# A change to a kernel

A Trainium2 kernel in Tile. Each change is traced through the code before it is run; then its result is given, and at the end why.

## The inputs

From the reference program:

~~~python
kernel_name = 'mk_seq_postln_d1_jaxref_r4_4c2e28'
~~~

The reference program's inputs, by name, type and shape:

~~~text
L0_attn_X: float32 [4, 2048, 256]
L0_attn_Wq: float32 [256, 256]
L0_attn_bq: float32 [256]
L0_attn_Wk: float32 [256, 256]
L0_attn_bk: float32 [256]
L0_attn_Wv: float32 [256, 256]
L0_attn_bv: float32 [256]
L0_ffn_router_w: float32 [256, 16]
L0_ffn_router_bias: float32 [16]
L0_ffn_expert_gate_w: float32 [15, 256, 128]
L0_ffn_expert_up_w: float32 [15, 256, 128]
L0_ffn_expert_down_w: float32 [15, 128, 256]
L0_ffn_conv_w: float32 [128, 256, 3]
L0_ffn_shared_up_w: float32 [256, 128]
L0_ffn_shared_down_w: float32 [128, 256]
~~~

## The kernel

This version passes the check below. Parts that the changes do not touch are left out, as marked.

~~~python
from contextlib import ExitStack
import concourse.bass as bass
import concourse.tile as tile
from concourse import mybir
from concourse.bass import ds
from concourse.masks import make_identity
from concourse._compat import with_exitstack
F32 = mybir.dt.float32
I32 = mybir.dt.int32
U32 = mybir.dt.uint32
AF = mybir.ActivationFunctionType
ALU = mybir.AluOpType
AX = mybir.AxisListType
PSUM = bass.MemoryType.PSUM
DRAM = bass.MemoryType.DRAM
P = 128
B, L, D = 4, 2048, 256
H, HD = 16, 16
BLK = 32
NB = L // BLK
NSEL = 256
NT = B * L
E, NI = 16, 128
TB = 512
# ... lines 25 to 31 left out
def constants(nc, pool):
    c = {}
    ident = pool.tile([P, P], F32, tag="ident", name="ident")
# ... lines 35 to 79 left out
        for row, value in pairs:
# ... lines 81 to 91 left out
    pick = pool.tile([P, P], F32, tag="pick", name="pick")
    turn = pool.tile([P, P], F32, tag="turn", name="turn")
    for a in range(2):
        half = slice(64 * a, 64 * a + 64)
# ... lines 96 to 113 left out
    c.update(ident=ident, perm=perm, j64=j64, base=base, modd=modd, meven=meven, iota=iota, eps=eps)
    return c
def project_any(tc, c, x, weights, tables, sums):
    nc = tc.nc
    ident = c["ident"]
    with ExitStack() as st:
        wp = st.enter_context(tc.tile_pool(name="a_w", bufs=1))
        p2 = st.enter_context(tc.tile_pool(name="a_2", bufs=3))
        p6 = st.enter_context(tc.tile_pool(name="a_6", bufs=6))
        ps_t = st.enter_context(tc.tile_pool(name="a_pt", bufs=3, space=PSUM))
        ps_p = st.enter_context(tc.tile_pool(name="a_pp", bufs=4, space=PSUM))
        wT, bs = [], []
        for i, (w, b) in enumerate(weights):
# ... lines 127 to 130 left out
            pt = ps_t.tile([P, 2, D], F32, tag="pt", name=f"ptw{i}")
# ... lines 132 to 140 left out
        for ch in range(NCHUNK):
# ... lines 142 to 146 left out
            for kc in range(2):
                pt = ps_t.tile([P, TB], F32, tag="pt", name=f"pt{ch}_{kc}")
# ... lines 149 to 179 left out
def select_any(tc, c, sums, nd, keep):
    nc = tc.nc
    ident, iota = c["ident"], c["iota"]
    qsum, ksum, vsum = sums
    with ExitStack() as st:
        p1 = st.enter_context(tc.tile_pool(name="b_1", bufs=1))
        p2 = st.enter_context(tc.tile_pool(name="b_2", bufs=2))
# ... lines 187 to 189 left out
        for half in range(2):
# ... lines 191 to 243 left out
        at = p1.tile([P, NSEL], U32, tag="at", name="at")
# ... lines 245 to 269 left out
        first = edge[:, 0:NSEL]
# ... lines 271 to 285 left out
        nc.vector.tensor_copy(keep["rows"], codeT[:, 0:2, :, :])
# ... lines 287 to 299 left out
        for par in range(2):
            half = slice(par * 64, par * 64 + 64)
# ... lines 302 to 328 left out
        for g4 in range(8):
# ... lines 330 to 334 left out
            lt = p2.tile([NB, 512], F32, tag="lt", name=f"lt{g4}")
            nc.scalar.copy(lt, pl[0:NB, :])
            for i in range(4):
                n = 4 * g4 + i
                cc, oc, b = n // 8, (n // 4) % 2, n % 4
# ... lines 340 to 349 left out
def attend_any(tc, c, tables, keep, att):
# ... lines 351 to 354 left out
    with ExitStack() as st:
        pg = st.enter_context(tc.tile_pool(name="c_g", bufs=3))
        p1 = st.enter_context(tc.tile_pool(name="c_1", bufs=1))
        p2 = st.enter_context(tc.tile_pool(name="c_2", bufs=2))
        ps_ = st.enter_context(tc.tile_pool(name="c_s", bufs=5))
        psS = st.enter_context(tc.tile_pool(name="c_ps", bufs=1, space=PSUM))
# ... lines 361 to 369 left out
        def scores(g, tp, s):
# ... lines 371 to 397 left out
            pS = psS.tile([P, 4, 512], F32, tag="pS", name=f"pS{g}_{tp}")
# ... lines 399 to 419 left out
            s["tiles"].append((sb, vt))
        def maxima(g, s):
# ... lines 422 to 431 left out
            mt = p2.tile([P, 8, 33], F32, tag="mt", name=f"mt{g}")
# ... lines 433 to 436 left out
        def values(g, tp, s):
            sb, vt = s["tiles"][tp]
            nc.vector.tensor_tensor(
                sb, sb, bcast(s["m"][:, 64 * tp : 64 * tp + 64], 32), op=ALU.subtract
            )
            for u in range(2):
                t = 2 * tp + u
                pr = sb[:, 32 * u : 32 * u + 32, :]
                nc.scalar.activation(pr, pr, AF.Exp, scale=0.25)
                pT = p2.tile([P, 32, 32], F32, tag="pT", name=f"pT{g}_{t}")
                nc.vector.transpose(
                    pT.rearrange("p s q -> p (s q)"), pr.rearrange("p s k -> p (s k)")
                )
                v = vbd[u]
                for j in range(4):
                    rows = slice(32 * j, 32 * j + 32)
                    nc.gpsimd.tensor_copy(v[rows, :, j, 0:HD], vt[rows, u])
                pO = psO.tile([P, 2, 512], F32, tag="pO", name=f"pO{g}_{t}")
                for n in range(32):
                    x, y = n % 4, n // 4
                    nc.tensor.matmul(
                        pO[32 * x : 32 * x + 32, y // 4, (y % 4) * 68 : (y % 4) * 68 + 68],
                        lhsT=pT[:, n, :],
                        rhs=v[:, n].rearrange("p j d -> p (j d)"),
                        start=True,
                        stop=True,
                    )
                ob = p2.tile([P, 32, 17], F32, tag="ob", name=f"ob{g}_{t}")
                nc.scalar.copy(
                    ob.rearrange("p (a n) d -> p a (n d)", a=2), pO[:, :, 0:272]
                )
                nc.vector.transpose(s["o"][:, t], ob.rearrange("p n d -> p d n"))
        def combine(g, s):
# ... lines 470 to 488 left out
            mx = p2.tile([P, 2, 33], F32, tag="mx", name=f"mx{g}")
# ... lines 490 to 554 left out
        last = None
        for g in range(17):
            s = {"tiles": []}
# ... lines 558 to 568 left out
            last = s
NBAND = 3 * NB - 2
NOFF = NSEL - NBAND
OT = (4 * NOFF + 31) // 32
# ... lines 573 to 575 left out
KROWS, KFULL = 21, 22
def project(tc, c, pool, x, weights, dram, xsum):
    nc = tc.nc
    ident = c["ident"]
    out = {}
    with ExitStack() as st:
        wp = st.enter_context(tc.tile_pool(name="a_w", bufs=1))
        p2 = st.enter_context(tc.tile_pool(name="a_2", bufs=3))
        p6 = st.enter_context(tc.tile_pool(name="a_6", bufs=6))
        ps_t = st.enter_context(tc.tile_pool(name="a_pt", bufs=2, space=PSUM))
# ... lines 586 to 588 left out
        for i, (w, b) in enumerate(weights):
            wn = wp.tile([P, 2, D], F32, tag=f"wn{i}", name=f"wn{i}")
            nc.scalar.dma_start(out=wn, in_=w.rearrange("(o p) f -> p o f", p=P))
            pt = ps_t.tile([P, 2, D], F32, tag="pt", name=f"ptw{i}")
            for kc in range(2):
                for oc in range(2):
                    nc.tensor.transpose(
                        pt[:, kc, oc * P : (oc + 1) * P], wn[:, oc, kc * P : (kc + 1) * P], ident
                    )
            wt = pool.tile([P, 2, D], F32, tag=f"wt{i}", name=f"wt{i}")
            nc.vector.tensor_copy(wt, pt)
            wT.append(wt)
            bt = pool.tile([P, 2], F32, tag=f"bt{i}", name=f"bt{i}")
            nc.scalar.dma_start(out=bt, in_=b.rearrange("(o p) -> p o", p=P))
            bs.append(bt)
# ... lines 604 to 606 left out
        for i in range(3):
            vt = wp.tile([P, 4, H, 17], F32, tag=f"vt{i}", name=f"vt{i}")
            nc.gpsimd.memset(vt[:, :, :, 16:17], 1.0)
            vts.append(vt)
        for ch in range(NCHUNK):
# ... lines 612 to 615 left out
            for kc in range(2):
                pt = ps_t.tile([P, TB], F32, tag="pt", name=f"pt{ch}_{kc}")
                for j in range(4):
                    nc.tensor.transpose(
                        pt[:, j * P : (j + 1) * P], xt[:, j, kc * P : (kc + 1) * P], ident
                    )
                nc.scalar.copy(xT[:, kc, :], pt)
# ... lines 623 to 629 left out
            for i, (whole, tab) in enumerate((("qT", "tabq"), ("kT", "tabk"), (None, "tabv"))):
                for oc in range(2):
# ... lines 632 to 644 left out
                    else:
                        vb.append(pj)
# ... lines 647 to 654 left out
            for half in range(2):
                pv = ps_v.tile([P, 2, D], F32, tag="pv", name=f"pv{ch}_{half}")
                for jj in range(2):
                    j = 2 * half + jj
                    for oc in range(2):
                        nc.tensor.transpose(
                            pv[:, jj, oc * P : (oc + 1) * P], vb[oc][:, j * P : (j + 1) * P], ident
                        )
                nc.vector.tensor_copy(
                    vt[:, 2 * half : 2 * half + 2, :, 0:HD],
# ... lines 665 to 672 left out
def select(tc, c, wts, xsum, nd, dram, keep):
    nc = tc.nc
    ident = c["ident"]
    with ExitStack() as st:
        p1 = st.enter_context(tc.tile_pool(name="b_1", bufs=1))
        p2 = st.enter_context(tc.tile_pool(name="b_2", bufs=2))
        pst = st.enter_context(tc.tile_pool(name="b_ps", bufs=1, space=PSUM))
        psl = st.enter_context(tc.tile_pool(name="b_pl", bufs=2, space=PSUM))
        sums = []
        for i in range(2):
# ... lines 683 to 700 left out
            sums.append(sm)
        qsum, ksum = sums
        vh = p1.tile([NB, B, D], F32, tag="vh", name="vh")
        for half in range(2):
            pv = psl.tile([P, 512], F32, tag="pl", name=f"pvh{half}")
            for bb in range(2):
                b = 2 * half + bb
# ... lines 708 to 715 left out
            nc.vector.scalar_tensor_tensor(
                vh[:, 2 * half : 2 * half + 2, :],
# ... lines 718 to 724 left out
        for half in range(2):
            nc.gpsimd.iota(
                dist[half * 64 : half * 64 + 64, :], pattern=[[-1, NB]], base=0,
# ... lines 728 to 737 left out
        for par, m in enumerate((c["meven"], c["modd"])):
            q = p1.tile([P, 2, B * NB], F32, tag=f"qpar{par}", name=f"qpar{par}")
            nc.vector.tensor_scalar(q, qsum, m, None, op0=ALU.mult)
            qpar.append(q)
        low_ps = pst.tile([P, 4, 512], F32, tag="low", name="low_ps")
        low4 = low_ps.rearrange("p c (o b k) -> p c o b k", o=2, b=B)
        for par in range(2):
            for oc in range(2):
                for b in range(B):
                    for cc in range(4):
                        rows = slice(32 * cc, 32 * cc + 32)
                        nc.tensor.matmul(
                            low4[par * 64 : par * 64 + 64, cc, oc, b, :],
# ... lines 751 to 763 left out
        off = p1.tile([P, 32, NB], F32, tag="off", name="off")
        nc.vector.tensor_tensor(off, norm, rep(pen, 32), op=ALU.min)
        ndv = nd.rearrange("(b o c e) (q k) -> b o e q c k", b=B, o=2, c=4, k=NB)
        nview = off.rearrange("p (c o b) k -> p c o b k", c=4, o=2)
# ... lines 768 to 791 left out
        at = p1.tile([P, R8], U32, tag="at", name="at")
        for i in range(ROUNDS):
            e = slice(8 * i, 8 * i + 8)
            nc.vector.max(out=vals[:, 0, e], in_=lst)
            nc.vector.max_index(at[:, e], vals[:, 0, e], lst)
# ... lines 797 to 799 left out
        nc.vector.tensor_copy(pos[:, 0, :], at)
# ... lines 801 to 840 left out
        NS = OT * 32
# ... lines 842 to 871 left out
        first = edge[:, 0:NS]
        nc.vector.tensor_scalar(keep["pen"][:, 0, :], first, -BIG, None, op0=ALU.mult)
# ... lines 874 to 885 left out
        nc.vector.scalar_tensor_tensor(
            code[:, 3, :], hq, 1.0, first, op0=ALU.add, op1=ALU.mult
        )
        nc.vector.tensor_scalar(code[:, 3, :], code[:, 3, :], -1.0, None, op0=ALU.add)
        codeT = p1.tile([P, 4, OT, 32], F32, tag="codeT", name="codeT")
# ... lines 891 to 893 left out
        coded = p1.tile([P, 4, OT, B], F32, tag="coded", name="coded")
        for i in range(4):
            for n in range(4):
                k0 = (n - OT * i) % 4
                t0, m = (OT * i + k0) // 4, (OT - k0 + 3) // 4
# ... lines 899 to 901 left out
        nc.vector.tensor_copy(keep["rows"][:, 0:2], coded[:, 0:2])
        nc.vector.tensor_copy(keep["code"], coded[:, 2:4])
        pc = psl.tile([P, 512], F32, tag="pl", name="pc")
        nc.tensor.matmul(
            pc[:, 0 : OT * B], lhsT=c["turn"],
            rhs=coded[:, 1].rearrange("p t b -> p (t b)"), start=True, stop=True,
        )
        nc.vector.tensor_copy(
            keep["rows"][:, 2], pc[:, 0 : OT * B].rearrange("p (t b) -> p t b", b=B)
        )
        pth = psl.tile([P, 512], F32, tag="pl", name="pth")
        nc.tensor.transpose(pth[:, 0:P], thr1.to_broadcast([P, P]), ident)
        thr = p1.tile([P, 2, 2, 2, B], F32, tag="thr", name="thr")
        for par in range(2):
            half = slice(par * 64, par * 64 + 64)
            v = pth[half, 0:P].rearrange("p (j e b o l) -> p j e b o l", j=2, e=2, b=8, o=2)
            for lo in range(2):
                nc.vector.tensor_copy(
                    thr[half, lo], v[:, :, par, 0:B, :, lo].rearrange("p j b o -> p j o b")
# ... lines 921 to 934 left out
        for g4 in range(8):
            pl = psl.tile([P, 512], F32, tag="pl", name=f"pl{g4}")
            for i in range(4):
                nc.tensor.transpose(
                    pl[0:NB, i * P : (i + 1) * P], lowe[:, 4 * g4 + i, :], ident
                )
            lt = p2.tile([NB, 512], F32, tag="lt", name=f"lt{g4}")
            nc.scalar.copy(lt, pl[0:NB, :])
            for i in range(4):
                n = 4 * g4 + i
                cc, oc, b = n // 8, (n // 4) % 2, n % 4
                for par in range(2):
                    f = oc * P + (cc * 2 + par) * HD
# ... lines 948 to 956 left out
        for b in range(B):
            for o in range(2):
                for par in range(2):
                    for cc in range(4):
                        eng = nc.sync if par == 0 else nc.scalar
                        dst = dram["low"][b, 2 * o + cc // 2, :, :, 2 * (cc % 2) + par, :]
                        eng.dma_start(
                            out=dst.rearrange("c w x -> w c x"),
                            in_=lv[par * 64 : par * 64 + 64, b, cc, o],
                        )
# ... lines 967 to 972 stand in the diff
    GALL = 4 * B
    with ExitStack() as st:
        p1 = st.enter_context(tc.tile_pool(name="c_1", bufs=1))
        p2 = st.enter_context(tc.tile_pool(name="c_2", bufs=2))
        p3 = st.enter_context(tc.tile_pool(name="c_3", bufs=3))
        dp = st.enter_context(tc.tile_pool(name="c_d", bufs=1, space=DRAM))
        ps4 = st.enter_context(tc.tile_pool(name="c_p4", bufs=1, space=PSUM))
        ps2 = st.enter_context(tc.tile_pool(name="c_p2", bufs=1, space=PSUM))
        ps1 = st.enter_context(tc.tile_pool(name="c_p1", bufs=1, space=PSUM))
        NQ = 3
        qts, kts = [], []
        for i in range(NQ):
            qts.append(p1.tile([P, L], F32, tag=f"qt{i}", name=f"qt{i}"))
            kts.append(p1.tile([P, L + 64], F32, tag=f"kt{i}", name=f"kt{i}"))
# ... lines 987 to 1009 left out
        for i in range(NO):
# ... lines 1011 to 1014 left out
            qos.append(q)
            kbd.append(k)
        vbd = p1.tile([P, 32, 4, 17], F32, tag="vbd", name="vbd")
# ... lines 1018 to 1023 stand in the diff
            s = {"q": qts[g % NQ], "k": kts[g % NQ]}
            for j in range(4):
                f = ds(64 * i + HD * j, HD)
                nc.sync.dma_start(
                    out=s["q"][32 * j : 32 * j + HD, :], in_=dram["qT"][f, b * L : (b + 1) * L]
                )
                nc.sync.dma_start(
# ... lines 1031 to 1037 stand in the diff
            b, i = g // 4, g % 4
            src = dram["v"][b * L : (b + 1) * L, 68 * i : 68 * i + 68]
            inner = src[32 : 32 + 64 * (NG - 1), :].rearrange("(g p) f -> p g f", p=64)
            h = NG // 2
            parts = []
            for n in range(2):
# ... lines 1044 to 1055 left out
                parts.append(v)
            groups[g]["v"] = parts
        def row_max(g, u):
            s = groups[g]
            pa = ps4.tile([P, 4, 512], F32, tag="pa", name=f"pm{g}_{u}")
            for w in range(2):
                for n in range(4):
                    for j in range(4):
# ... lines 1064 to 1094 stand in the diff
            pa = ps4.tile([P, 4, 512], F32, tag="pa", name=f"ps{g}_{u}")
            for gg in range(4):
# ... lines 1097 to 1132 stand in the diff
                return
            b, t = k // OT, k % OT
            n = k % NO
            gt = p1.tile([P, 2, 512], F32, tag="gt", name=f"gt{k}")
            gv = p1.tile([P, 512], F32, tag="gv", name=f"gv{k}")
            scr = dp.tile([P, 2, 512], F32, tag=f"scr{k % 4}", name=f"scr{k}")
            for i in range(3):
                nc.gpsimd.indirect_dma_start(
                    out=gt[:, i, :] if i < 2 else gv,
                    out_offset=None,
                    in_=rows_of[i],
                    in_offset=bass.IndirectOffsetOnAxis(
                        ap=keep["rows"][:, i, t, b : b + 1], axis=0
                    ),
                )
            nc.sync.dma_start(out=scr, in_=gt)
            for j in range(4):
                for i in range(2):
                    src = scr[32 * j : 32 * j + 32, i, :].rearrange("s (d q) -> d s q", q=32)
                    rows = slice(32 * j, 32 * j + HD)
                    nc.sync.dma_start(
                        out=qos[n][rows] if i == 0 else kbd[n][rows, :, j % 2, :], in_=src
                    )
            tiles[k] = {"n": n, "gv": gv}
        def parts_of(t, i):
            own = [n for n in range(4) if (4 * t + n) // OT == i]
            a, z = own[0], own[-1] + 1
# ... lines 1160 to 1180 stand in the diff
            )
            e = p1.tile([P, 32, 32], F32, tag="eo", name=f"eo{k}")
            nc.vector.tensor_tensor(
                e, pa.rearrange("p a y e k -> p (a y e) k"), bcast(r2, 32), op=ALU.subtract
            )
            nc.scalar.activation(e, e, AF.Exp, scale=0.25)
            eT = p2.tile([P, 32, 32], F32, tag="eT", name=f"eT{k}")
            nc.vector.transpose(
                eT.rearrange("p n q -> p (n q)"), e.rearrange("p n k -> p (n k)")
            )
            d["e"] = eT
            vt = p1.tile([P, 32, HD], F32, tag="vt", name=f"vt{k}")
            nc.vector.transpose(
                vt.rearrange("p s d -> p d s"), d["gv"].rearrange("p (d k) -> p d k", k=32)
            )
            for xx in range(4):
                rows = slice(32 * xx, 32 * xx + 32)
                nc.gpsimd.tensor_copy(vbd[rows, :, xx, 0:HD], vt[rows])
# ... lines 1199 to 1231 stand in the diff
            NS = OT * 32
            rows = slice(32 * i, 32 * i + 32)
            r = lists[b][rows]
            pen = p1.tile([P, 2, NS], F32, tag="penb", name=f"pen{g}")
            for e in range(2):
                nc.vector.stream_shuffle(pen[rows, e, :], keep["pen"][rows, e, :], [b] * 32)
            m = p1.tile([P, 2, NS], F32, tag="mo", name=f"mo{g}")
            nc.vector.tensor_tensor_scan(
                m[rows, 0, :], pen[rows, 0, :], r, -BIG, ALU.add, ALU.max
            )
            nc.vector.tensor_tensor_scan(
                m[rows, 0, ::-1], pen[rows, 1, ::-1], m[rows, 0, ::-1], -BIG, ALU.add, ALU.max
            )
            nc.vector.tensor_tensor(m[rows, 1, :], r, m[rows, 0, :], op=ALU.subtract)
            nc.scalar.activation(m[rows, 1, :], m[rows, 1, :], AF.Exp, scale=0.25)
            ts = range(OT * i // 4, (OT * i + OT - 1) // 4 + 1)
            pt = ps1.tile([P, 512], F32, tag="pt", name=f"pw{g}")
            mT = p1.tile([P, 3, 2, 32], F32, tag="moT", name=f"moT{g}")
            s["mx"] = mT
            p4 = pt[:, 0:192].rearrange("p (t u q) -> p t u q", t=3, u=2)
            for k, t in enumerate(ts):
# ... lines 1253 to 1274 stand in the diff
                )
                hot = p1.tile([P, 2, 3, 256], F32, tag="hot", name=f"hot{g}")
                for u in range(2):
                    nc.vector.tensor_tensor(
                        hot[:, u], rep(c["byq"], 3), bcast(code[:, u], 256), op=ALU.is_equal
                    )
# ... lines 1281 to 1297 stand in the diff
            )
            if part == 2:
                s.pop("hot")
                none = p2.tile([P, 64], F32, tag="none", name=f"none{g}")
                nm = s["off"][:, 16].rearrange("p j w -> p (j w)")
                mx = s["off"][:, 17].rearrange("p j w -> p (j w)")
                nc.vector.tensor_scalar(none, nm, 0.5, -1e9, op0=ALU.is_lt, op1=ALU.mult)
                nc.vector.scalar_tensor_tensor(
                    mx, mx, 0.25, none, op0=ALU.mult, op1=ALU.add
                )
        def merge(g):
            b, i = g // 4, g % 4
            s = groups.pop(g)
            lt = p1.tile([P, 16, 4, 18], F32, tag="lt", name=f"lt{g}")
            for cc in range(4):
                nc.sync.dma_start(
                    out=lt[32 * cc : 32 * cc + 32].rearrange("p w j x -> p (w j x)"),
                    in_=dram["low"][b, i, cc].rearrange("w j x -> (w j x)").unsqueeze(0)
                    .to_broadcast([32, 16 * 4 * 18]),
                )
            ob = s["ob"]
            ot = s["off"].rearrange("p d j w -> p w j d")
            w = p2.tile([P, 3, 16, 4], F32, tag="w", name=f"w{g}")
# ... lines 1321 to 1327 stand in the diff
            parts = (mb, ot[:, :, :, 17], lt[:, :, :, 17])
            for k in range(3):
                nc.vector.tensor_tensor(w[:, k], parts[k], top, op=ALU.subtract)
            nc.scalar.activation(w, w, AF.Exp)
            for k, src in enumerate((ob, ot, lt)):
# ... lines 1333 to 1344 left out
            nc.vector.tensor_tensor(res, ob[:, :, :, 0:HD], bcast(w[:, 0], HD), op=ALU.mult)
            nc.gpsimd.tensor_tensor(tmp, tmp, oo, op=ALU.add)
            nc.vector.tensor_tensor(res, res, tmp, op=ALU.add)
            nc.sync.dma_start(
                out=att[b * L : (b + 1) * L, 64 * i : 64 * i + 64].rearrange(
                    "(w p) f -> p w f", p=P
# ... lines 1351 to 1404 stand in the diff
def normalise(nc, pool, eps, z, out, name):
    st = pool.tile([P, 4, 6], F32, tag="ln_st", name=f"ln_st{name}")
    mv = pool.tile([P, 4, 2], F32, tag="ln_mv", name=f"ln_mv{name}")
# ... lines 1408 to 1421 left out
SEGT = SEG // P
MAXT = (2 * SEG + NE * (P - 1)) // P
TRASH = MAXT * P
def experts(tc, c, x, att, w, xs, out):
    nc = tc.nc
    ident, iota, eps = c["ident"], c["iota"], c["eps"]
    rw, rb, gw, uw, dw, cw, su, sd = w
    with ExitStack() as st:
        wp = st.enter_context(tc.tile_pool(name="d_w", bufs=1))
        p1 = st.enter_context(tc.tile_pool(name="d_1", bufs=1))
        dp = st.enter_context(tc.tile_pool(name="d_d", bufs=1, space=DRAM))
        p2 = st.enter_context(tc.tile_pool(name="d_2", bufs=2))
        p3 = st.enter_context(tc.tile_pool(name="d_3", bufs=3))
        p4 = st.enter_context(tc.tile_pool(name="d_4", bufs=4))
        px = st.enter_context(tc.tile_pool(name="d_x", bufs=2))
        pg = st.enter_context(tc.tile_pool(name="d_g", bufs=6))
        ps_m = st.enter_context(tc.tile_pool(name="d_pm", bufs=2, space=PSUM))
# ... lines 1439 to 1448 left out
        before = wp.tile([P, P], F32, tag="before", name="before")
# ... lines 1450 to 1468 left out
        for k in range(2):
            pm = ps_m.tile([P, TB], F32, tag="pm", name=f"pmc{k}")
            for tap in range(3):
                nc.tensor.transpose(
                    pm[:, tap * P : tap * P + P], cwn[:, k * P : k * P + P, tap], ident
# ... lines 1474 to 1479 left out
        def route(s, ch, xT):
# ... lines 1481 to 1489 left out
            pr = p2.tile([P, 4, E], F32, tag="pr", name=f"pr{ch}")
# ... lines 1491 to 1493 left out
            nc.vector.tensor_tensor(pr, lg, bcast(sc[:, 0, :], E), op=ALU.subtract)
            nc.scalar.activation(pr, pr, AF.Exp)
            nc.vector.tensor_reduce(sc[:, 1, :], pr, axis=AX.X, op=ALU.add)
            nc.vector.reciprocal(sc[:, 1, :], sc[:, 1, :])
            nc.vector.tensor_tensor(pr, pr, bcast(sc[:, 1, :], E), op=ALU.mult)
            m8 = p2.tile([P, 4, 8], F32, tag="m8", name=f"m8_{ch}")
            i8 = p2.tile([P, 4, 8], U32, tag="i8", name=f"i8_{ch}")
            for j in range(4):
                nc.vector.max(out=m8[:, j, :], in_=pr[:, j, :])
                nc.vector.max_index(i8[:, j, :], m8[:, j, :], pr[:, j, :])
# ... lines 1504 to 1526 left out
        def dense(s, ch):
            nonlocal prev
# ... lines 1529 to 1532 left out
            at = p2.tile([P, 4, D], F32, tag="at", name=f"da{ch}")
            nc.sync.dma_start(out=at, in_=att[tok, :].rearrange("(j p) f -> p j f", p=P))
            nc.gpsimd.tensor_tensor(xt, xt, at, op=ALU.add)
# ... lines 1536 to 1543 left out
            for k in range(2):
                pm = ps_m.tile([P, TB], F32, tag="pm", name=f"pmx{ch}_{k}")
                for j in range(4):
                    nc.tensor.transpose(
                        pm[:, j * P : j * P + P], x1[:, j, k * P : k * P + P], ident
                    )
                nc.scalar.copy(xT[:, k, 2 : TB + 2], pm)
# ... lines 1551 to 1573 left out
            for half in range(2):
                py = ps_y.tile([P, 2, D], F32, tag="py", name=f"py{ch}_{half}")
                for jj in range(2):
                    j = 2 * half + jj
# ... lines 1578 to 1581 left out
                a2 = acc[:, 2 * half : 2 * half + 2, :]
                nc.vector.tensor_tensor(a2, a2, py, op=ALU.add)
            nc.scalar.dma_start(out=accd[tok, :].rearrange("(j p) f -> p j f", p=P), in_=acc)
        def place(s, i):
            n = E * SEGT
            cnt = s["cnt"].rearrange("p e t -> p (e t)")
            pa = ps_m.tile([P, TB], F32, tag="pm", name=f"pla{i}")
            nc.tensor.matmul(pa[:, 0:n], lhsT=before, rhs=cnt, start=True, stop=True)
# ... lines 1590 to 1596 left out
            end, start, tiles, tend, adj = (sm[:, q, :] for q in range(5))
# ... lines 1598 to 1600 left out
            nc.vector.tensor_tensor(tiles, end, start, op=ALU.subtract)
            nc.vector.tensor_scalar(si, tiles, float(P - 1), None, op0=ALU.add)
            nc.vector.tensor_scalar(si, si, 7, None, op0=ALU.logical_shift_right)
            nc.vector.tensor_copy(tiles, si)
            nc.vector.tensor_tensor_scan(tend, ones[:, 0:E], tiles, 0.0, ALU.mult, ALU.add)
            nc.vector.tensor_tensor(adj, tend, tiles, op=ALU.subtract)
# ... lines 1607 to 1610 left out
            nc.vector.tensor_tensor(run2, run2, pa[:, 0:n], op=ALU.add)
# ... lines 1612 to 1631 left out
            nc.vector.tensor_copy(s["of"], tf)
        def scatter(s, i):
            for t in range(SEGT):
                for k in range(2):
# ... lines 1636 to 1641 left out
                    tc.declare_no_dep(
                        d.ins, group=f"scatter{i}", reason="no two choices have the same row"
                    )
                    tc.add_to_no_dep_group(f"scatter{i}", d.ins)
                    s["sent"].append(d.ins)
        PE = mybir.EngineType.PE
        tiles = {}
        def load(i, t):
            if t % 2 == 0:
# ... lines 1651 to 1664 left out
                for j in range(n):
                    tiles[i, t + j] = {"x": xr[:, j, :]}
        def turn(i, t):
            d = tiles[i, t]
            pm = ps_m.tile([P, TB], F32, tag="pm", name=f"sT{i}_{t}")
            for k in range(2):
                nc.tensor.transpose(pm[:, k * P : k * P + P], d["x"][:, k * P : k * P + P], ident)
            xT = p4.tile([P, 2, P], F32, tag="sxT", name=f"sxT{i}_{t}")
            nc.scalar.copy(xT.rearrange("p k n -> p (k n)"), pm[:, 0 : 2 * P])
            d["xT"] = xT
        def inner(i, t):
            d = tiles[i, t]
            e = nc.values_load(
                segs[i]["of"][0:1, t : t + 1], engines=[PE], min_val=0, max_val=NE - 1,
                skip_runtime_bounds_check_because="clamped to the last expert, and a count",
# ... lines 1680 to 1693 left out
        def turn_h(i, t):
            d = tiles[i, t]
            pm = ps_m.tile([P, TB], F32, tag="pm", name=f"hT{i}_{t}")
            nc.tensor.transpose(pm[:, 0:P], d["h"], ident)
# ... lines 1698 to 1700 left out
        def outer(i, t):
            d = tiles.pop((i, t))
            py = ps_y.tile([P, 2, D], F32, tag="py", name=f"sy{i}_{t}")
# ... lines 1704 to 1709 left out
            nc.scalar.copy(y, py[:, 0, :])
            nc.sync.dma_start(out=ys[i][t * P : (t + 1) * P, :], in_=y)
        def gather(s, i, cc):
            got = []
            for j in range(4):
                for k in range(2):
                    y = pg.tile([P, D], F32, tag=f"y{k}", name=f"y{i}_{cc}_{j}_{k}")
                    nc.gpsimd.indirect_dma_start(
                        out=y, out_offset=None, in_=ys[i],
                        in_offset=bass.IndirectOffsetOnAxis(
                            ap=s["back"][:, k, 4 * cc + j : 4 * cc + j + 1], axis=0
                        ),
                    )
                    got.append(y)
            return got
        def final(s, i, cc):
            ch = i * (SEGT // 4) + cc
# ... lines 1727 to 1729 left out
            got = gather(s, i, cc)
            for j in range(4):
                for k in range(2):
                    nc.vector.scalar_tensor_tensor(
                        acc[:, j, :], got[2 * j + k], s["w"][:, k, 4 * cc + j : 4 * cc + j + 1],
# ... lines 1735 to 1742 left out
        def first(i):
            s = {
                "x1": px.tile([P, SEGT, D], F32, tag="x1", name=f"x1_{i}"),
                "hot": px.tile([P, 2, E, SEGT], F32, tag="hot", name=f"hot{i}"),
                "cnt": px.tile([P, E, SEGT], F32, tag="cnt", name=f"cnt{i}"),
# ... lines 1748 to 1751 left out
                "of": px.tile([1, MAXT], I32, tag="of", name=f"of{i}"),
            }
            segs.append(s)
# ... lines 1755 to 1778 left out
        first(0)
        for e0 in range(0, NE, 5):
            es = slice(e0, e0 + 5)
# ... lines 1782 to 1791 left out
        for i in range(NSEG):
            if i + 1 < NSEG:
                first(i + 1)
            routed(i)
        for cc in range(nf):
            final(segs[-1], NSEG - 1, cc)
@with_exitstack
def kernel_body(ctx: ExitStack, tc, x, wq, bq, wk, bk, wv, bv, *rest):
# ... lines 1800 to 1802 left out
    of = out.flatten_outer_dims()
# ... lines 1804 to 1822 left out
    with tc.tile_pool(name="keepf", bufs=1) as kf:
        keep = {
            "rows": kf.tile([P, 3, OT, B], I32, tag="rows", name="rows"),
# ... lines 1826 to 1829 left out
        with tc.tile_pool(name="sumf", bufs=1) as sp:
# ... lines 1831 to 1847 left out
        with arms.Else():
            with ExitStack() as st:
# ... lines 1850 to 1866 left out
                with tc.tile_pool(name="sums", bufs=1) as sp:
                    sums = [
# ... lines 1869 to 1880 left out
def kernel(**inputs):
# ... lines 1882 to 1887 left out
    arrays, args = {}, []
    for name in _INS:
        a = _np.ascontiguousarray(inputs[name])
        arrays[f"in_{name}_dram"] = a
        args.append(
            nc.dram_tensor(
# ... lines 1894 to 1896 left out
    for i, (shape, dtype) in enumerate(_OUTS):
        dt = _mybir.dt.from_np(_np.dtype(dtype))
        args.append(nc.dram_tensor(f"out_{i}_dram", shape, dt, kind="ExternalOutput").ap())
# ... lines 1900 to 1903 left out
~~~

## The check

Each version is built for the chip and then run in the instruction-level simulator with its race detector on. The run must end, and the outputs must be finite and agree with the reference within bounds. A version can fail by a data race, a semaphore race, a deadlock, NaN or inf, wrong values, a read of memory that it has not written, or a refusal by the build. The simulator fills memory that was never written with NaN and refuses most reads of bytes that still belong to an earlier tile. Tile gives a tile its slot at its first write; tiles of one tag take their slots in the order in which the code first writes them, while other ready work may be reordered; a deadlock over slots is found when the kernel is built. The race detector takes semaphore waits and drains, with what follows from them, as order. Queue order serves between TensorE's matmuls and transposes, except in the row-tile case below; on another engine it does not order a compute instruction's write after an earlier compute instruction's read, whatever the distance. It also counts as data races, when nothing orders them, two engines on one PSUM bank and 32-partition quadrant, reads included; two matmuls from different row tiles of one tiling mode into one bank and quadrant; and two Pool instructions in which different Q7 cores both read or both write the same 16 partitions, the cores being counted from each operand's start partition. A wait on an engine's compute instruction covers its earlier compute instructions. Most reads of SBUF or PSUM bytes last written under another tensor's name are refused, padding included.

## Change 1, to the kernel above

~~~diff
--- before.py
+++ after.py
@@ -967,6 +967,12 @@
 def attend(tc, c, dram, keep, att):
     nc = tc.nc
     ident = c["ident"]
+    def matmul(*args, **kw):
+        return tc.keep_in_program_order(nc.tensor.matmul(*args, start=True, stop=True, **kw))
+    def add_matmul(*args, **kw):
+        return tc.keep_in_program_order(nc.tensor.matmul(*args, **kw))
+    def transpose(*args):
+        return tc.keep_in_program_order(nc.tensor.transpose(*args))
     rows_of = [dram[n].rearrange("n (h d) q -> (n h) (d q)", d=HD) for n in ("tabq", "tabk", "tabv")]
     NG = L // 64
     NU = NG // 4
@@ -1018,6 +1024,8 @@
         nc.vector.memset(vbd, 0.0)
         for xx in range(4):
             nc.vector.memset(vbd[32 * xx : 32 * xx + 32, :, xx, 16:17], 1.0)
+        po = ps1.tile([P, 512], F32, tag="po", name="po")
+        nc.vector.memset(po, 0.0)
         groups = {}
         def load(g):
             b, i = g // 4, g % 4
@@ -1031,7 +1039,7 @@
                     out=s["k"][32 * j : 32 * j + HD, BLK : BLK + L],
                     in_=dram["kT"][f, b * L : (b + 1) * L],
                 )
-            s["m"] = p2.tile([P, 4, 16], F32, tag="m", name=f"m{g}")
+            s["m"] = p2.tile([P, 2, 4, 8], F32, tag="m", name=f"m{g}")
             s["ob"] = p2.tile([P, 16, 4, 17], F32, tag="ob", name=f"ob{g}")
             groups[g] = s
         def load_v(g):
@@ -1064,31 +1072,27 @@
                         cc = (n + j) % 4
                         blk = 8 * u + 4 * w + cc
                         rows = slice(32 * j, 32 * j + KROWS)
-                        nc.tensor.matmul(
+                        matmul(
                             pa[32 * cc : 32 * cc + 32, j, 96 * w : 96 * w + 96],
                             lhsT=s["q"][rows, BLK * blk : BLK * blk + BLK],
                             rhs=s["k"][rows, BLK * blk : BLK * blk + 96],
-                            start=True,
-                            stop=True,
                         )
             nc.vector.tensor_reduce(
-                s["m"][:, :, 2 * u : 2 * u + 2],
+                s["m"][:, u // 4, :, 2 * (u % 4) : 2 * (u % 4) + 2],
                 pa[:, :, 0:192].rearrange("p j (w k) -> p j w k", k=96),
                 axis=AX.X,
                 op=ALU.max,
             )
-        def lay_max(g):
+        def lay_max(g, h):
             s = groups[g]
-            pt = ps1.tile([P, 512], F32, tag="pt", name=f"pmt{g}")
-            nc.tensor.transpose(pt[0:64, 0:P], s["m"].rearrange("p j w -> p (j w)"), ident)
-            mt = p2.tile([64, P], F32, tag="mt", name=f"mt{g}")
-            nc.scalar.activation(mt, pt[0:64, 0:P], AF.Copy, scale=-1.0)
+            pt = ps1.tile([P, 512], F32, tag="pt", name=f"pmt{g}_{h}")
+            transpose(pt[0:32, 0:P], s["m"][:, h].rearrange("p j w -> p (j w)"), ident)
+            mt = p2.tile([32, P], F32, tag="mt", name=f"mt{g}_{h}")
+            nc.scalar.activation(mt, pt[0:32, 0:P], AF.Copy, scale=-1.0)
             for j in range(4):
+                row = s["q"][32 * j + KROWS : 32 * j + KROWS + 1, 1024 * h : 1024 * h + 1024]
                 nc.scalar.dma_start(
-                    out=s["q"][32 * j + KROWS : 32 * j + KROWS + 1, :].rearrange(
-                        "o (w t) -> o w t", w=16
-                    ),
-                    in_=mt[16 * j : 16 * j + 16, :],
+                    out=row.rearrange("o (w t) -> o w t", w=8), in_=mt[8 * j : 8 * j + 8, :]
                 )
         def scores(g, u):
             s = groups[g]
@@ -1097,36 +1101,38 @@
                 w = 4 * u + gg
                 for j in range(4):
                     rows = slice(32 * j, 32 * j + KFULL)
-                    nc.tensor.matmul(
+                    matmul(
                         pa[:, j, 64 * gg : 64 * gg + 64],
                         lhsT=s["k"][rows, 64 * w : 64 * w + P],
                         rhs=s["q"][rows, 64 * w : 64 * w + 64],
-                        start=True,
-                        stop=True,
                     )
             e = p2.tile([P, 4, 256], F32, tag="e", name=f"e{g}_{u}")
             nc.scalar.activation(e, pa[:, :, 0:256], AF.Exp, scale=0.25)
             s["e", u] = e
-        def values(g, u, half):
+        def values(g, u):
             s = groups[g]
-            e = s["e", u]
-            if half == 0:
-                s["po"] = ps1.tile([P, 2, 4, 17], F32, tag="po", name=f"po{g}_{u}")
-            po = s["po"]
-            for gg in (2 * half, 2 * half + 1):
+            e = s.pop(("e", u))
+            for gg in range(4):
                 w = 4 * u + gg
                 v = s["v"][w // (NG // 2)][:, w % (NG // 2)]
                 for j in range(4):
-                    nc.tensor.matmul(
-                        po[64 * (gg % 2) : 64 * (gg % 2) + 64, gg // 2, j, :],
-                        lhsT=e[:, j, 64 * gg : 64 * gg + 64],
-                        rhs=v[:, j, :],
-                        start=True,
-                        stop=True,
-                    )
-            if half == 1:
-                nc.vector.tensor_copy(s["ob"][:, 2 * u : 2 * u + 2], po)
-                s.pop(("e", u))
+                    matmul(
+                        po[32 * j : 32 * j + 17, 64 * gg : 64 * gg + 64],
+                        lhsT=v[:, j, :],
+                        rhs=e[:, j, 64 * gg : 64 * gg + 64],
+                    )
+            oT = p2.tile([P, 256], F32, tag="oT", name=f"oT{g}_{u}")
+            nc.scalar.copy(oT, po[:, 0:256])
+            s["oT", u] = oT
+        def turn_values(g, u):
+            s = groups[g]
+            oT = s.pop(("oT", u))
+            for w in range(2):
+                transpose(po[:, 256 + P * w : 256 + P * w + P], oT[:, P * w : P * w + P], ident)
+            nc.vector.tensor_copy(
+                s["ob"][:, 2 * u : 2 * u + 2],
+                po[:, 256:512].rearrange("p (w j d) -> p w j d", w=2, j=4)[:, :, :, 0:17],
+            )
         tiles = {}
         def fetch(k):
             if k >= B * OT or k in tiles:
@@ -1160,21 +1166,24 @@
             if a == 0 or z - a == 1:
                 return [(a, z)]
             return [(a, a + 1), (a + 1, z)] if a == 1 else [(a, z)]
-        def off_scores(g, k):
-            s, d = groups[g], tiles[k]
+        def off_scores(k, half):
+            d = tiles[k]
             n = d["n"]
-            pa = ps2.tile([P, 2, 8, 2, 32], F32, tag="px", name=f"pS{k}")
-            for y in range(8):
+            if half == 0:
+                d["pa"] = ps2.tile([P, 2, 8, 2, 32], F32, tag="px", name=f"pS{k}")
+            pa = d["pa"]
+            for y in range(4 * half, 4 * half + 4):
                 for xx in range(4):
                     for a in range(2):
                         rows = slice(64 * a, 64 * a + 64)
-                        nc.tensor.matmul(
+                        matmul(
                             pa[32 * xx : 32 * xx + 32, a, y],
                             lhsT=qos[n][rows, 4 * y + xx, :],
                             rhs=kbd[n][rows, 4 * y + xx],
-                            start=True,
-                            stop=True,
                         )
+            if half == 0:
+                return
+            d.pop("pa")
             r2 = p2.tile([P, 32], F32, tag="r2", name=f"r2_{k}")
             nc.vector.tensor_reduce(
                 r2, pa.rearrange("p a y e k -> p (a y e) k"), axis=AX.X, op=ALU.max
@@ -1199,33 +1208,31 @@
             r2T = p2.tile([P, 32], F32, tag="r2T", name=f"r2T{k}")
             nc.vector.transpose(r2T, r2)
             d["r"] = r2T
-        def off_values(g, k):
+        def off_values(k):
             d = tiles[k]
             b, t = k // OT, k % OT
             po = ps2.tile([P, 2, 512], F32, tag="px", name=f"pO{k}")
             for y in range(8):
                 for j in range(4):
                     n = 16 * (j // 2) + 2 * y + j % 2
-                    nc.tensor.matmul(
+                    matmul(
                         po[32 * j : 32 * j + 32, y // 4, (y % 4) * 68 : (y % 4) * 68 + 68],
                         lhsT=d["e"][:, n, :],
                         rhs=vbd[:, n].rearrange("p x d -> p (x d)"),
-                        start=True,
-                        stop=True,
                     )
             pr = ps1.tile([P, 512], F32, tag="pt", name=f"pr{k}")
             for i in sorted({(4 * t + n) // OT for n in range(4)}):
                 own = [n for n in range(4) if (4 * t + n) // OT == i]
                 a, z = 32 * own[0], 32 * own[-1] + 32
                 rows = slice(32 * i, 32 * i + 32)
-                nc.tensor.matmul(
-                    pr[rows, a:z], lhsT=d["r"], rhs=c["pick"][:, a:z], start=True, stop=True
+                matmul(
+                    pr[rows, a:z], lhsT=d["r"], rhs=c["pick"][:, a:z]
                 )
                 o = 32 * (4 * t - OT * i)
                 nc.vector.tensor_copy(lists[b][rows, o + a : o + z], pr[rows, a:z])
             ob = p1.tile([P, 32, 17], F32, tag="obo", name=f"obo{k}")
             nc.scalar.copy(ob.rearrange("p (a n) d -> p a (n d)", a=2), po[:, :, 0:272])
-            nc.vector.transpose(sums[b][:, t], ob.rearrange("p n d -> p d n"))
+            nc.vector.transpose(sums[t], ob.rearrange("p n d -> p d n"))
         def off_weights(g):
             b, i = g // 4, g % 4
             s = groups[g]
@@ -1253,22 +1260,22 @@
                 for a, z in parts_of(t, i):
                     o = 32 * (4 * t - OT * i)
                     for u in range(2):
-                        nc.tensor.matmul(
+                        matmul(
                             p4[32 * a : 32 * z, k, u], lhsT=m[rows, u, o + 32 * a : o + 32 * z],
-                            rhs=ident[rows, rows], start=True, stop=True,
+                            rhs=ident[rows, rows],
                         )
             nc.gpsimd.memset(mT, 0.0)
             for k, t in enumerate(ts):
                 for a, z in parts_of(t, i):
                     sl = slice(32 * a, 32 * z)
                     nc.scalar.copy(mT[sl, k], p4[sl, k])
-                    o = sums[b][sl, t]
+                    o = sums[t][sl]
                     nc.gpsimd.tensor_tensor(o, o, rep(mT[sl, k, 1], 17), op=ALU.mult)
-        def off_sum(g, part):
+        def off_sum(g, part, half):
             b, i = g // 4, g % 4
             s = groups[g]
             ts = range(OT * i // 4, (OT * i + OT - 1) // 4 + 1)
-            if part == 0:
+            if part == 0 and half == 0:
                 code = p2.tile([P, 2, 3], F32, tag="codeg", name=f"codeg{g}")
                 nc.vector.tensor_scalar(
                     code, keep["code"][:, :, ts[0] : ts[0] + 3, b], -256.0 * i, None, op0=ALU.add
@@ -1281,17 +1288,23 @@
                 s["hot"] = hot
                 s["off"] = p2.tile([P, 18, 4, 16], F32, tag="oo", name=f"oo{g}")
             d0, d1 = 8 * part, min(8 * part + 8, 18)
-            ph = ps1.tile([P, 512], F32, tag="pt", name=f"ph{g}_{part}")
-            for d in range(d0, d1):
-                for cc in range(4):
-                    for k, t in enumerate(ts):
-                        nc.tensor.matmul(
+            if half == 0:
+                s["ph"] = ps1.tile([P, 512], F32, tag="pt", name=f"ph{g}_{part}")
+            ph = s["ph"]
+            e0, e1 = (d0, d0 + 4) if half == 0 else (d0 + 4, d1)
+            for d in range(e0, min(e1, d1)):
+                for k, t in enumerate(ts):
+                    for cc in range(4):
+                        add_matmul(
                             ph[32 * cc : 32 * cc + 32, 64 * (d - d0) : 64 * (d - d0) + 64],
-                            lhsT=sums[b][:, t, d, :] if d < 17 else s["mx"][:, k, 0, :],
+                            lhsT=sums[t][:, d, :] if d < 17 else s["mx"][:, k, 0, :],
                             rhs=s["hot"][:, d // 17, k, 64 * cc : 64 * cc + 64],
                             start=k == 0,
                             stop=k == 2,
                         )
+            if half == 0 and part < 2:
+                return
+            s.pop("ph")
             n = 64 * (d1 - d0)
             nc.scalar.copy(
                 s["off"][:, d0:d1].rearrange("p d j w -> p (d j w)"), ph[:, 0:n]
@@ -1321,7 +1334,8 @@
             t = p2.tile([P, 5, 16, 4], F32, tag="t", name=f"t{g}")
             mb, top = t[:, 3], t[:, 4]
             nc.vector.tensor_scalar(
-                mb, s["m"].rearrange("p j w -> p w j"), 0.25, None, op0=ALU.mult
+                mb.rearrange("p (h w) j -> p h w j", h=2),
+                s["m"].rearrange("p h j w -> p h w j"), 0.25, None, op0=ALU.mult
             )
             nc.vector.tensor_tensor(top, mb, ot[:, :, :, 17], op=ALU.max)
             nc.vector.tensor_tensor(top, top, lt[:, :, :, 17], op=ALU.max)
@@ -1351,54 +1365,65 @@
                 ),
                 in_=res.rearrange("p w j d -> p w (j d)"),
             )
-        lists, sums = {}, {}
-        def off_steps():
-            fetch(0)
-            for g in range(GALL):
+        lists = {}
+        sums = [p1.tile([P, 17, 32], F32, tag=f"o{t}", name=f"o{t}") for t in range(OT)]
+        def pieces():
+            for g in range(GALL + 1):
                 b, i = g // 4, g % 4
-                if i == 0:
-                    lists[b] = p2.tile([P, OT * 32], F32, tag="r", name=f"r{b}")
-                    sums[b] = p1.tile([P, OT, 17, 32], F32, tag="o", name=f"o{b}")
-                first = (OT * i + 3) // 4
-                last = (OT * i + OT - 1) // 4
-                for t in range(first, last + 1):
-                    k = b * OT + t
-                    fetch(k + 1)
-                    off_scores(g, k)
-                    yield g
-                    off_values(g, k)
-                    tiles.pop(k)
-                    yield g
-                off_weights(g)
-                yield g
-                for part in range(3):
-                    off_sum(g, part)
-                    yield g
-        off = off_steps()
+                steps = [(0, 0), (0, 1), (1, 0), (1, 1), (2, 0)] if g > 0 else []
+                if g < GALL:
+                    if i == 0:
+                        lists[b] = p2.tile([P, OT * 32], F32, tag="r", name=f"r{b}")
+                    for t in range((OT * i + 3) // 4, (OT * i + OT - 1) // 4 + 1):
+                        k = b * OT + t
+                        yield g, lambda: (fetch(k), fetch(k + 1), off_scores(k, 0))
+                        yield g, lambda: off_scores(k, 1)
+                        for _ in range(2):
+                            if steps:
+                                step = steps.pop(0)
+                                yield g, lambda: off_sum(g - 1, *step)
+                        yield g, lambda: (off_values(k), tiles.pop(k))
+                for step in steps:
+                    yield g, lambda: off_sum(g - 1, *step)
+                if g < GALL:
+                    yield g, lambda: off_weights(g)
+        off = pieces()
+        ahead = [next(off)]
+        def more(g):
+            if ahead and ahead[0][0] <= g:
+                ahead.pop()[1]()
+                nxt = next(off, None)
+                if nxt:
+                    ahead.append(nxt)
+                return True
         load(0)
         load_v(0)
         for g in range(GALL + 1):
             if g + 1 < GALL:
                 load(g + 1)
+            laid = False
             for u in range(NU):
                 if g < GALL:
                     row_max(g, u)
                 if g > 0 and u > 0:
-                    values(g - 1, u - 1, 0)
+                    values(g - 1, u - 1)
+                more(g)
+                if g < GALL and u >= 4 and not laid and "ph" not in groups.get(g - 1, {}):
+                    lay_max(g, 0)
+                    laid = True
                 if g > 0:
                     scores(g - 1, u)
-                if g > 0 and u > 0:
-                    values(g - 1, u - 1, 1)
-                if g < GALL:
-                    next(off, None)
-                    if g % 4 == 0 and u in (3, 7):
-                        next(off, None)
+                    if u > 0:
+                        turn_values(g - 1, u - 1)
+                more(g)
             if g > 0:
-                for half in range(2):
-                    values(g - 1, NU - 1, half)
+                values(g - 1, NU - 1)
+            while more(g):
+                pass
             if g < GALL:
-                lay_max(g)
+                lay_max(g, 1)
             if g > 0:
+                turn_values(g - 1, NU - 1)
                 merge(g - 1)
                 if g < GALL:
                     load_v(g)
~~~

### Trace

1. Hunks in order.
 - `attend` gains wrappers around PE instructions with `tc.keep_in_program_order`.
 - `po` becomes one persistent PSUM bank, memset to 0.
 - `m` becomes [P,2,4,8].
 - `row_max` indexes `m` by half; `lay_max(g, h)` works in halves through tag "pt" (1 slot).
 - `values` swaps its operands into `po[:, 0:256]`, copies to a new tile `oT` (p2), and `turn_values` transposes into `po[:, 256:512]`.
 - `off_scores` is split in two over "px".
 - `sums` becomes nine tiles `o{t}` reused by every batch.
 - `off_sum` is split in halves with `ph` held open, and its k and cc loops swap.
 - `merge` reads `m` in the new layout.
 - The driver uses `pieces()` and `more(g)`.

2. PSUM space. ps4 holds 4 banks, ps2 "px" 2, ps1 "pt" 1 and "po" 1, which is 8. The old `po` also took one padded bank. In SBUF the nine `o{t}` tiles are 17*32*4 = 2176 B each, 19584 B as before; the new `oT` adds 2*1024 B, and `mt` keeps its 512 B row. The full total depends on omitted lines, so it is not formed.

3. Are rows 17..31 of each quadrant of `po` written before `nc.scalar.copy(oT, po[:, 0:256])`? The matmul writes only `po[32 * j : 32 * j + 17, ...]`. `nc.vector.memset(po, 0.0)` covers all 128 partitions under the same tile. By the Trainium skill's PSUM page, start=True clears only bits and leaves unwritten data, so zeros remain. The transposes touch columns 256:512 only. The zeros reach `oT`, and the transpose never meets NaN.

4. Shapes of `values`: lhsT `v[:, j, :]` is [128,17], rhs [128,64], output [17,64] at a quadrant start. For w=0 the transpose takes columns gg=0,1, so query partition 64*(gg%2)+q matches the old layout; free index 32j+d is read back as (w j d) with d cut to 17. Destination `ob[:, 2u:2u+2]` is [P,2,4,17]. Correct.

5. Bank conflict on `po`: PE, ACT and DVE all use it. One tile is shared, and Tile serializes two engines in the same bank of a tensor. Chain for u: matmuls, ACT copy, transposes, DVE copy, matmuls of u+1. Every PE write here has K=128, hence one row tile.

6. Row tiles elsewhere. `row_max` writes row group j to bank j; `off_scores` row half a writes bank a, since [8,2,32] is 512 fp32. `off_weights` uses one row group i inside its tile, and its neighbours in "pt" come after a release by readers. No clash.

7. Accumulation in `off_sum`. Per quadrant cc the new order still gives k=0 (start), 1, 2 for one d before the next d. Other quadrants are independent on `first_mm`. Halves: part 0 runs d 0..3 then 4..7; part 1 runs 8..11 then 12..15; part 2 has e0,e1 = 16,20 capped at 18 and does not return early. All 18 d are covered.

8. Could "pt" deadlock while `ph` is open? NBAND=190, NOFF=66, OT=295//32=9. Group i=0 has t=0,1,2; the others have two each. Pieces for g>0 run: 0 S, 1 S, 2 (0,0), 3 (0,1), 4 V, 5 S, 6 S, 7 (1,0), 8 (1,1), 9 V, and so on. `ph` is open between pieces 2-3 and 7-8. Piece 2u is the first `more` of trip u. Between 2 and 3 (u=1) only `scores` and `turn_values` run. Between 7 (end of u=3) and 8 (first of u=4) only `row_max` and `values` run. `lay_max(g,0)` is tested after piece 8, when `ph` is popped, so it fires at u=4. `pr` and `pw` appear only at V and W. For i=0 the tail is 10 S, 11 S, 12 (2,0), 13 V, 14 W: 15 pieces in 16 calls. For i>0, (2,0) and W follow piece 9. At g=0 there are no sums, and `groups.get(-1, {})` is empty.

9. "px": S half 0, S half 1, then V, with no other user in between. V needs `eT`, made from the finished `pa`. With PE order forced, each slot wait depends only on earlier PE work. "pa" alternates `row_max` and `scores`; "e" (2 slots) sees values(u-1) before scores(u). No cycle is found.

10. `gv` and `gt` have one slot, and `fetch(k + 1)` stands before the reader of gv(k) in half 1. Does that wait close a cycle? The reader is the DVE transpose into `vt`; it needs gv(k), already fetched, and the `vt` slot, freed by the earlier Pool copies of k-1. Half 1's PE work needs only `kbd`/`qos` of k. Nothing there needs fetch(k+1), and Tile may order ready work ahead of it.

11. Closures: `more` calls the lambda before `next(off, None)`, so k, g and step still hold that yield's values. `tiles.pop(k)` comes after `off_values`.

12. `sums` reuse across batches. At g=4, V writes o0..o2 while off_sum(3) reads ts 6,7,8: disjoint. At g=1, V writes o3,o4 while off_sum(0) reads o0..o2; off_weights(1) rescales o2 only after all five steps. Each o{t} is fully written by the transpose before reading. Rows of another group in a shared tile meet a `hot` of zero, since their codes, shifted by 256*i, lie outside 0..255. `moT` (one slot) is read by (2,0) before the next W.

13. `lay_max` halves: u 0..3 fill half 0, done by u=4. `mt` rows are 8j+w, sent to columns 1024h+128w+p; this matches blk = 8u+4w+cc. Row 21 of q is outside `KROWS` = 21, so row_max does not read it. Half 1 follows u=7. `scores(g)` comes in the next iteration.

14. Lifetimes: `m` (2 slots) is written in iteration g and merged at the end of g+1; `oo` is written and merged in the same iteration. The merge order is drain, `turn_values`, `merge`, so `off` and `ob` are complete. `mb.rearrange("p (h w) j -> p h w j", h=2)` agrees with w = 8h+w'.

15. Weighing: no fault follows from the printed lines. The riskiest new access is the ACT read of all of `po[:, 0:256]`, closed by `nc.vector.memset(po, 0.0)`; next is `ph` held open in the single "pt" slot, closed by the test `"ph" not in groups.get(g - 1, {})`. What remains is slot ordering under forced PE order and the small space growth. The version is expected to pass.

Verdict before the run: it passes the check (chance of passing: 77 in 100).

### Result

The version passed the check. It also gave the right result on a Trainium2 chip.

## Why change 1 passed

A near version deadlocked:

~~~text
DeadlockException: Deadlock detected!
Tile lt15_21663 (needed by I-21664, InstDMACopy from kernel.py::1326) is waiting for a slot of tag 'lt' of pool 'c_1' (bufs=1); all of that tag's slots are held by lt14_21129.
Tile pmt15_1_21118 (needed by I-21119, InstMatmult from kernel.py::975) is waiting for a slot of tag 'pt' of pool 'c_p1' (bufs=1); all of that tag's slots are held by ph15_0_20903.
If the tiles on a line above must be live at the same time, raise bufs= for their tag or give some of them another tag.
  line 1931, in kernel: with _tile.TileContext(nc) as tc:
~~~

From that version to this one:

~~~diff
--- before.py
+++ after.py
@@ -1368,6 +1368,5 @@
         lists = {}
         sums = [p1.tile([P, 17, 32], F32, tag=f"o{t}", name=f"o{t}") for t in range(OT)]
-        def off_steps():
-            fetch(0)
+        def pieces():
             for g in range(GALL + 1):
                 b, i = g // 4, g % 4
@@ -1378,29 +1377,24 @@
                     for t in range((OT * i + 3) // 4, (OT * i + OT - 1) // 4 + 1):
                         k = b * OT + t
-                        fetch(k + 1)
-                        for half in range(2):
-                            off_scores(k, half)
-                            yield g
+                        yield g, lambda: (fetch(k), fetch(k + 1), off_scores(k, 0))
+                        yield g, lambda: off_scores(k, 1)
                         for _ in range(2):
                             if steps:
-                                off_sum(g - 1, *steps.pop(0))
-                                yield g
-                        off_values(k)
-                        tiles.pop(k)
-                        yield g
+                                step = steps.pop(0)
+                                yield g, lambda: off_sum(g - 1, *step)
+                        yield g, lambda: (off_values(k), tiles.pop(k))
                 for step in steps:
-                    off_sum(g - 1, *step)
-                    yield g
+                    yield g, lambda: off_sum(g - 1, *step)
                 if g < GALL:
-                    off_weights(g)
-                    yield g
-            while True:
-                yield GALL + 1
-        off = off_steps()
-        at = next(off)
+                    yield g, lambda: off_weights(g)
+        off = pieces()
+        ahead = [next(off)]
         def more(g):
-            nonlocal at
-            if at <= g:
-                at = next(off)
+            if ahead and ahead[0][0] <= g:
+                ahead.pop()[1]()
+                nxt = next(off, None)
+                if nxt:
+                    ahead.append(nxt)
+                return True
         load(0)
         load_v(0)
@@ -1425,6 +1419,6 @@
             if g > 0:
                 values(g - 1, NU - 1)
-            while at <= g:
-                more(g)
+            while more(g):
+                pass
             if g < GALL:
                 lay_max(g, 1)
~~~

The easiest place to break is `lay_max(g, 1)`, which needs the single "pt" slot right after the drain `while more(g): pass`. It holds because no piece tagged g+1 has run by then. Each piece is yielded unexecuted with its own g, and `if ahead and ahead[0][0] <= g` looks at that tag before `ahead.pop()[1]()` runs the piece.

The near version yielded g after the work. There `at` named the piece already done, so `if at <= g` in `more` ran one piece too many, the first of g+1, already within the trips over u. For earlier groups that piece is `off_scores`, which uses "px". At g=15 the next generator group is 16, which has only sums, so the extra piece is `off_sum(15, 0, 0)`. It runs at the twelfth `more(15)` call, at u=5, and opens `ph15_0` before `lay_max(15, 1)`.

The message shows this: `pmt15_1` waits for tag 'pt', held by `ph15_0`. Its second half comes only in iteration 16, and `tc.keep_in_program_order` puts those matmuls behind the blocked transpose. `lt15` waiting on `lt14` is likely a consequence: `turn_values` and `merge(14)` stand after `lay_max(15, 1)`.

The deciding rule, from the message and the code: where `tc.keep_in_program_order` fixes the order of PE's work, a one-slot tile must have its closing PE work issued before the PE work that first writes the tag's next tile. In the passing version `ph15_0` opens in iteration 16, where `if g < GALL` excludes `lay_max`. The build found the cycle, so the near version never reached a chip.

The trace in hindsight. Step 8 came closest: its piece counts hold (from g=1 to g=15: 15 for i=0, 12 for the others), and `ph` is closed by piece 8 before the test at u=4. It tested only `lay_max(g, 0)`, however. It traced neither `lay_max(g, 1)` after the drain, where the near version broke at g=15, nor iteration 16.

Step 15 is false in "closed by the test `"ph" not in groups.get(g - 1, {})`": that test guards half 0 alone, and at u=4 it is already true for every g. Half 1 is kept safe by the tag compared before the piece runs. Step 11 quoted the call before `next(off, None)`, but only for closures.

The result settles the slot doubts of steps 9 and 10 and the unformed space total of step 2.

To carry over. When a generator interleaves work that holds a one-slot PSUM tile across pieces, check whether its yielded tag names the piece done or the piece next. Run every call that steps it, the drain included, by hand at the last group, where the next piece may be of another kind.
